# A change to a kernel

A Trainium2 kernel in raw Bass. Each change is traced through the code before it is run; then its result is given, and at the end why.

## The kernel

This version passes the check below. Parts that the changes do not touch are left out, as marked.

~~~python
from contextlib import ExitStack
import concourse.bass as bass
import numpy as np
from concourse import mybir
N, E, D, NREL, NH, HD = 3750, 120000, 256, 8, 4, 64
NB = 30
TAIL = N - (NB - 1) * 128
PAIRS = (E + NB * 255) // 256
CH = 2 * PAIRS
# ... lines 10 to 16 stand in the diff
GROUPS1 = [(k, min(G, END1 - k)) for k in range(0, END1, G)]
UNITS = [(k, 1) for k in range(G - (SLOTS - TWOS), G)] + [(k, 2) for k in range(G, END1, 2)]
ENT = 2 * NB + 3
ENDS = [(3 * i, 3 * i + 3, 3 * i + 4, 3 * i + 5, 3 * i + 6) for i in range(8)] + [
    (24, 26, 27, 28, 29), (26, 27, 29, 29, None), (27, NB, 30, None, None)]
ER, EC = 125, 960
PARTS = (slice(0, 112), slice(112, ER))
EP = E + 128
ROW0 = D + NH
WIDE = NREL * (ROW0 + NH)
CW = 424
FAR = 1048576.0
NEG = -1e30
CUT = 1e31
BIG = float(2.0**100)
F32, I32, BF16, FR = mybir.dt.float32, mybir.dt.int32, mybir.dt.bfloat16, mybir.dt.float32r
UPPER = -4096
ND = 5
CUTS = 15
SIGNS = 21
TURN = 25
EASED = 15
ALU = mybir.AluOpType
ACT = mybir.ActivationFunctionType
AX = mybir.AxisListType.X
VE, SE, SYE = mybir.EngineType.DVE, mybir.EngineType.Activation, mybir.EngineType.SP
def program(nc, x, src, dst, et, w0, al, ar, hb0, basis, comp, loopw, hb1, gam, bet, out):
    tab0 = nc.dram_tensor("tab0", [NB * 128 * NREL, ROW0], F32).ap()
    tab1 = nc.dram_tensor("tab1", [NB * 128 * NREL, D], F32).ap()
    w1d = nc.dram_tensor("w1d", [128, 2, 2048], F32).ap()
    xn = nc.dram_tensor("xn", [NB, 128, D], F32).ap()
    tab1p = tab1.rearrange("(q r) f -> q (r f)", r=NREL)
# ... lines 49 to 55 left out
    maskd = nc.dram_tensor("maskd", [6, KT, 4, 4, G], F32).ap()
    rtot = nc.dram_tensor("rtot", [ER], F32).ap()
    ctx = ExitStack()
    with ctx:
# ... lines 60 to 63 left out
        def over(name, shape, dt, at):
            return nc.alloc_sbuf_tensor_at(name, shape, dt, offset=at)[tuple(slice(None) for _ in shape)]
# ... lines 66 to 70 left out
        Z = sb("Z", [128, 2 * G * ROW0])
# ... lines 72 to 79 left out
        OHZ = sb("OHZ", [128, 2 * G * 128])
        OH = OHZ.rearrange("p (s k d) -> p s k d", s=2, d=128)
        ERB = ACC[:, 6656:6656 + NB * 32]
        DLB = OHZ[:, G * 128:].bitcast(BF16).rearrange("p (s k e) -> p s k e", s=2, e=128)
# ... lines 84 to 93 left out
        KI = sb("KI", [128, KT * 128], I32)
# ... lines 95 to 99 left out
        before, ident, after = IDX[:, 0:128], IDX[:, 1:129], IDX[:, 2:130]
# ... lines 101 to 131 left out
        kid = sb("kid", [128, KT])
# ... lines 133 to 156 left out
        ERG = sb("ERG", [128, G // 2, 96], BF16)
# ... lines 158 to 170 left out
        EV = sb("EV", [128, G * 4])
        E2 = sb("E2", [128, G * 4])
# ... lines 173 to 184 left out
        MC = sb("MC", [128, 2, KT])
# ... lines 186 to 205 left out
        def sort_if_needed(e):
# ... lines 207 to 225 left out
            def piece(i, second):
# ... lines 227 to 249 left out
                if second:
                    link(e.tensor_tensor(pos, cnt, rank, ALU.add))
                    link(e.tensor_copy(qn[:, 1:2], pos))
                    at = bass.IndirectOffsetOnAxis(ap=qn[:, 1:2], axis=0)
                    e.indirect_dma_start(sdst, at, dcf, None).then_inc(q_p[second], 16)
                    e.indirect_dma_start(skey, at, key, None).then_inc(q_p[second], 16)
# ... lines 256 to 298 left out
        s_sc, s_ty, s_es, s_oh, s_pick, s_eg = (sem(f"s_{n}") for n in ("sc", "ty", "es", "oh", "pick", "eg"))
# ... lines 300 to 303 left out
            sem(f"s_{n}") for n in ("sr", "pair", "add", "acc", "o1", "ge", "pl"))
        s_sg, s_ki = sem("s_sg"), sem("s_ki")
        o_dve, o_act, o_pool = (sem(f"o_{n}") for n in ("dve", "act", "pool"))
        d_x = [sem(f"d_x{i}") for i in range(6)]
        d_e = [sem(f"d_e{i}") for i in range(4)]
        d_w = [sem(f"d_w{i}") for i in range(4)]
        d_a = [sem(f"d_a{i}") for i in range(2)]
        d_m = sem("d_m")
        d_b = sem("d_b")
        d_key = sem("d_key")
        s_prm, s_xn, s_ht, s_own = (sem(f"s_{n}") for n in ("prm", "xn", "ht", "own"))
        d_xb, d_xn = ([sem(f"d_{n}{i}") for i in range(2)] for n in ("xb", "xn"))
        d_st = [sem(f"d_st{j}") for j in range(4)]
        d_back, d_hb = sem("d_back"), sem("d_hb")
        d_el = sem("d_el")
        d_w1 = sem("d_w1s")
        d_off = sem("d_off")
        d_dlt, d_qd, d_mk = (sem(f"d_{n}") for n in ("dlt", "qd", "mk"))
        d_tab = [sem(f"d_tab{i}") for i in range(2)]
        d_gm, d_gq = sem("d_gm"), sem("d_gq")
        d_dlb = [sem(f"d_dlb{i}") for i in range(2)]
        d_typ = sem("d_typ")
        d_ty = [sem(f"d_ty{i}") for i in range(2)]
        d_fe = [[sem(f"d_fe{i}{j}") for j in range(4)] for i in range(2)]
        d_wj = sem("d_wj")
        d_out = sem("d_out")
        d_rows = sem("d_rows")
        NG = len(GROUPS)
        full = (NB - 1) * 128
        XS = ((0, 2), (2, 6), (6, 14), (14, 22), (22, NB - 1))
        NORMS = [(0, 2), (2, 3), (3, 6)] + [(a, a + 3) for a in range(6, NB, 3)]
        NPAIR = CH // 2
# ... lines 336 to 341 stand in the diff
            return next(i for i, (a, c) in enumerate(NORMS) if b < c) + 1
        def hx_of(b, i):
            return HXA[:, i, b, :] if b < ND else HX[:, i, b % 2, :]
        def product_no(b, j):
            if b < ND:
                return 4 * b + j + 1 if j < 4 else 4 * ND + b + 1
            return 5 * b + j + 1
        def reuses_hx(b):
            return b >= ND + 2
        def pair_no(g, q):
            return (GROUPS[g][0] - PAD) // 2 + q
        def units_before(k):
            return sum(a < k for a, n in UNITS)
        def units_of(g):
            k0, n = GROUPS1[g]
            return range(units_before(k0), units_before(k0 + n))
        def quarters(g):
            return -(-GROUPS[g][1] // 8)
        def batch_no(g, c):
            return sum(quarters(i) for i in range(g)) + c // 8
        def halves(g):
            return 2 if GROUPS[g][1] > 4 else 1
        def scored(g, half):
            return sum(halves(i) for i in range(g)) + half + 1
        def all_scored(g):
            return scored(g, halves(g) - 1)
# ... lines 368 to 374 stand in the diff
            return 6 if 0 < g < NG - 2 else 4
        def landed(layer, g, k):
            if layer == 0:
                return d_fe[g % 2][0], sum(16 * GROUPS[i][1] for i in range(g % 2, g + 1, 2))
            before = sum(16 * GROUPS[i][1] for i in range(g % 2, NG, 2)) if k == 0 else 0
            return d_fe[g % 2][k], before + sum(16 * (part(i, c) == k) for i in range(g % 2, g + 1, 2) for c in range(GROUPS1[i][1])
                                               if not absent(GROUPS1[i][0] + c))
        def part(g, c):
            return c // 4 if g == len(GROUPS1) - 1 else c // 8
        def absent(k):
            return k < UNITS[0][0]
        def rows0(g):
            return FE[:, g % 2, 0:GROUPS[g][1], :]
        def rows1(g, k):
            return FE[:, g % 2, k, 0:D]
# ... lines 390 to 403 stand in the diff
            return PB[2 + j % 2 if r >= LATE else (0, 6, 7, 1)[j]]
        def own_bank(r):
            return PB[2 + r - LATE if r >= LATE else 0]
        def flipped(r):
            return HTL[max(r - LATE, 0)]
        def block_rows(e, engine, r, t):
            if r == NB - 1:
                return t[full:full + min(128, t.shape[0] - full)]
            at = nc.values_load_multi_w_load_instructions(
                nbi[0:1, r:r + 1], engines=[engine], min_val=0, max_val=(NB - 2) * 128, skip_runtime_bounds_check_because=
                "the table of ranks holds the numbers of blocks 0 to NB - 2, times 128")[1]
            return t[bass.ds(at[0], 128)]
        class Order:
            def __init__(self, own):
                self.own, self.count, self.past = own, {}, []
            def of(self, s=None):
                s = s or self.own
                self.count[s.num] = n = self.count.get(s.num, 0) + 1
                self.past = [(s, n), *self.past[:1]]
                return s, 1
            def last(self, k=1):
                return self.past[k - 1]
        def head_rows(n):
            return (lambda t: t.rearrange("p (h k) -> p h k", h=4),
                    lambda t: t.rearrange("p (h k) -> p h k", h=4)[:, :, 0],
                    lambda t: t.rearrange("p (h k) -> p h k", h=4)[:, :, n - 1])
        cgv, g0, m0, fz, fe, fm = (g4[:, i, :] for i in range(6))
        rings = (6, 7, 1, 0), (6, 7, 1, 2, 3)
        def bank(p):
            return PB[rings[0][p % 4] if p < NPAIR else rings[1][(p - NPAIR) % 5]]
        def features(t, j):
            return t[:, 2 * ROW0 * j:2 * ROW0 * (j + 1)].rearrange("p (r f) -> p r f", f=ROW0)[:, :, 0:D]
# ... lines 436 to 443 left out
        ctx.enter_context(nc.allow_non_contiguous_dma(reason="columns of at most 125 words"))
        block = ctx.enter_context(nc.Block())
        @block.sync
        def _(sp):
# ... lines 448 to 522 left out
            def load_targets(g):
                k0, n = GROUPS[g]
# ... lines 525 to 527 left out
            def load_types(g):
                k0, n = GROUPS[g]
# ... lines 530 to 533 left out
            def load_masks(g):
                k0, n = GROUPS[g]
                w = 4 // mask_loads(g)
                for h in range(0, 4, w):
                    sp.dma_start(MK[:, :, n * h:n * h + n * w],
                                 maskd[:, k0 // 128, k0 % 128 // G, h:h + w, k0 % G:k0 % G + n].rearrange("(o i) h k -> o i (h k)", o=1)).then_inc(d_gm, 16)
            def load_steps(g):
                k0, n = GROUPS[g]
# ... lines 542 to 554 left out
            def load_block(r):
                if r > 1:
                    sp.wait_ge(s_h, NB + r - 1)
                    sp.wait_ge(d_xn[r % 2], 16 * (r // 2))
                t = block_rows(sp, SYE, r, x)
                sp.dma_start(XB[0:t.shape[0], r % 2, :], t).then_inc(d_xb[r % 2], 16)
            def store_block(r):
                sp.wait_ge(s_xn, r + 1)
                sp.dma_start(xn[r], XB[:, r % 2, :]).then_inc(d_xn[r % 2], 16)
            def store_table(r):
                t = block_rows(sp, SYE, r, tab1p)
                for j in range(4):
                    sp.wait_ge(s_ev, moved(r, j))
                    sp.dma_start(t[:, 512 * j:512 * j + 512], ST1[:, j, :]).then_inc(d_st[j], 16)
            sp.wait_ge(s_mm, 5 * NB)
            sp.wait_ge(s_ev, 3 * NB)
            sp.wait_ge(d_el, 16 * ND)
            sp.wait_ge(d_w1, 32)
            for i in range(2):
                sp.wait_ge(d_tab[i], 16 * (NB // 2 + 2 * i))
            sp.wait_ge(s_h, NB)
            sp.dma_start(W1[:, :, :], w1d).then_inc(d_wj, 16)
            sp.dma_start(LWS[:, :, :], loopw.rearrange("(c p) o -> p c o", p=128)).then_inc(d_wj, 16)
            sp.dma_start(HB1[:, :], hb1.rearrange("(o n) -> o n", o=1)).then_inc(d_wj, 16)
            sp.dma_start(HB0[:, :], hb0.rearrange("(o n) -> o n", o=1).to_broadcast([128, D])).then_inc(d_hb, 16)
            sp.wait_ge(s_prm, 1)
            load_block(0)
            load_block(1)
            for g in range(NG):
                if g + 1 < NG:
                    sp.wait_ge(s_z, g + 1)
                    load_masks(g + 1)
                    sp.wait_ge(s_mx, g + 1)
                    load_steps(g + 1)
                if g + 2 < NG:
                    sp.wait_ge(s_sc, all_scored(g))
                    load_targets(g + 2)
                    sp.wait_ge(s_ty, all_scored(g))
                    load_types(g + 2)
                r = finished_in(g)
                if 0 <= r < LATE:
                    store_block(r)
                    load_block(r + 2)
                    store_table(r)
            sp.wait_ge(s_fx, NG)
# ... lines 600 to 611 stand in the diff
                sp.wait_ge(d_st[j], 16 * NB)
            sp.wait_ge(s_own, NB)
            for b in range(0, NB, 5):
                sp.dma_start(X[:, b:b + 5, :], xn[b:b + 5].rearrange("b p f -> p b f")).then_inc(d_back, 16)
            for b in range(NB):
                t = block_rows(sp, SYE, b, out)
                sp.wait_ge(s_pl, b + 1)
                sp.dma_start(t, X[0:t.shape[0], b, :]).then_inc(d_out, 16)
            sp.wait_ge(d_out, NB * 16)
        @block.gpsimd
        def _(pool):
            o = Order(o_pool)
            pool.memset(IDX[:, :], 0.0).then_inc(*o.of())
            pool.memset(MX[:, :], 0.0).then_inc(*o.of())
            pool.memset(ZR[:, :], 0.0).then_inc(*o.of())
            pool.memset(ones[:, :], 1.0).then_inc(*o.of())
            pool.memset(zer[:, :], 0.0).then_inc(*o.of())
            pool.memset(QQ[:, :], 0.0).then_inc(*o.of())
            pool.memset(sp4[:, :], 0.0).then_inc(*o.of())
            pool.memset(cnp[:, :], 0.0).then_inc(*o.of())
            pool.iota(iob[:, :], [[1, 128]], base=0, channel_multiplier=0,
                      allow_small_or_imprecise_dtypes=True).then_inc(*o.of())
            pool.iota(io30[:, :], [[1, NB]], base=0, channel_multiplier=0,
                      allow_small_or_imprecise_dtypes=True).then_inc(*o.of())
            pool.iota(key16[:, :], [[32, 4], [1, 4]], base=0, channel_multiplier=0,
                      allow_small_or_imprecise_dtypes=True).then_inc(*o.of())
            pool.iota(kid[:, :], [[128, KT]], base=0, channel_multiplier=1,
                      allow_small_or_imprecise_dtypes=True).then_inc(*o.of())
            pool.wait_ge(*o.last())
            pool.affine_select(out=ident[:, :], in_=ident[:, :], compare_op=ALU.not_equal, fill=1.0,
                               base=0, pattern=[[-1, 128]], channel_multiplier=1).then_inc(*o.of(s_const))
            pool.affine_select(out=MX[:, :], in_=MX[:, :], compare_op=ALU.not_equal, fill=1.0,
                               base=-127, pattern=[[-1, 128]], channel_multiplier=1).then_inc(*o.of())
            pool.affine_select(out=ZR[:, :], in_=ZR[:, :], compare_op=ALU.not_equal, fill=1.0,
# ... lines 646 to 681 left out
            for t in range(KT):
                at = bass.IndirectOffsetOnAxis(ap=offi[:, t:t + 1], axis=0)
                pool.indirect_dma_start(TD[:, t, :], None, sdst, at).then_inc(d_off, 16)
                pool.indirect_dma_start(TK[:, t, :], None, skey, at).then_inc(d_off, 16)
            pool.wait_ge(d_off, 16 * 2 * KT)
            relation_weights(1, range(7, NREL))
            def fetch(layer, g, tab, width):
                k0, n = (GROUPS, GROUPS1)[layer][g]
                for k in range(n):
# ... lines 691 to 702 left out
                    if layer and k % 8 == 0 and g >= 2:
                        pool.wait_ge(s_pair, NPAIR + units_before(k0 - 2 * G + k + (16 if g == len(GROUPS1) - 1 else 8)))
                    if layer and absent(k0 + k):
                        continue
                    at = bass.IndirectOffsetOnAxis(ap=KI[:, k0 + k:k0 + k + 1], axis=0)
                    to = FE[:, g % 2, k, 0:width] if layer else rows0(g)[:, k, :]
                    pool.indirect_dma_start(to, None, tab, at).then_inc(d_fe[g % 2][part(g, k) * layer], 16)
# ... lines 710 to 716 left out
            for g in range(NG):
                fetch(0, g, tab0, ROW0)
            pool.wait_ge(s_es, NG)
            for t in range(KT):
                at = bass.IndirectOffsetOnAxis(ap=offi1[:, t:t + 1], axis=0)
                pool.indirect_dma_start(TD[:, t, :], None, sdst, at).then_inc(d_off, 16)
                pool.indirect_dma_start(ERM[:, 128 * t:128 * t + 128], None, skey, at).then_inc(d_off, 16)
# ... lines 724 to 732 left out
        def _(dv):
# ... lines 734 to 738 left out
            dv.tensor_copy(pid[:, 0:1], kid[:, 0:1]).then_inc(*o.of())
# ... lines 740 to 803 left out
            def units_first():
# ... lines 805 to 819 left out
                on(dv.tensor_scalar(inc[:, :], inc[:, :], float(TWOS), None, ALU.min))
                on(dv.tensor_scalar(bse[:, :], bse[:, :], float(TWOS), None, ALU.min))
                on(dv.tensor_scalar(end61[:, twos], inc[:, :], float(G), None, ALU.add))
                on(dv.tensor_tensor(nbf[:, :], inc[:, :], bse[:, :], ALU.subtract))
                on(dv.tensor_scalar(bse[:, :], bse[:, :], float(G), None, ALU.add))
# ... lines 825 to 827 left out
                on(dv.tensor_tensor_scan(end61[:, ones_], nch[:, :], zer[:, :], float(UNITS[0][0]), ALU.add, ALU.add))
# ... lines 829 to 831 left out
                for i, end in ((0, UNITS[0][0]), (NB + 1, G), (ENT - 1, FAR)):
                    on(dv.memset(end61[:, i:i + 1], float(end)))
                    on(dv.memset(base61[:, i:i + 1], FAR))
                on(dv.tensor_tensor(t61, over_chunks(end61), kid[:, :].unsqueeze(2).to_broadcast([128, KT, ENT]), ALU.is_le))
# ... lines 836 to 851 left out
                on(dv.scalar_tensor_tensor(off1[:, :], kid[:, :], 128.0, off1[:, :], ALU.mult, ALU.add))
                on(dv.tensor_scalar(off1[:, :], off1[:, :], float(E), None, ALU.min))
# ... lines 854 to 872 left out
                on(dv.tensor_scalar(unit_at[:, 0:64], PB[5][0:KT, 384:512:2], float(ROW0), None, ALU.mult))
                on(dv.tensor_scalar(unit_at[:, 64:64 + G], PB[5][0:KT, 384:384 + G], float(ROW0), None, ALU.mult))
# ... lines 875 to 906 left out
                on(dv.tensor_tensor(gt29, down(inc), over_ranks(inc), ALU.is_gt))
                on(dv.tensor_reduce(nch[:, 0:NB - 1], gt29, AX, ALU.add))
                yield
                on(dv.tensor_tensor(is29, over_ranks(nch), down(io30), ALU.is_equal))
                on(dv.tensor_tensor(gt29, is29, over_ranks(inc), ALU.mult))
                on(dv.tensor_reduce(nbf[:, 0:NB - 1], gt29, AX, ALU.add))
                yield
                on(dv.tensor_tensor(gt29, is29, over_ranks(stt), ALU.mult))
                on(dv.tensor_reduce(rst[:, 0:NB - 1], gt29, AX, ALU.add))
                on(dv.tensor_copy(nbi[:, 0:NB - 1], nbf[:, 0:NB - 1]))
                on(dv.tensor_scalar(number, nbi[:, 0:NB - 1], 31, None, ALU.bitwise_and))
                on(dv.tensor_copy(prm[:, 0:NB - 1], number))
                on(dv.tensor_scalar(nbi[:, 0:NB - 1], nbi[:, 0:NB - 1], 5, None, ALU.arith_shift_right))
                on(dv.tensor_copy(rct[:, 0:NB - 1], nbi[:, 0:NB - 1]))
                on(dv.tensor_copy(rst[:, NB - 1:NB], stt[:, NB - 1:NB]))
                on(dv.tensor_copy(rct[:, NB - 1:NB], bse[:, NB - 1:NB]))
                dv.memset(prm[:, NB - 1:NB], NB - 1.0).then_inc(*o.of())
                yield
            def edge_counts():
                dv.wait_ge(*o.last(2))
                dv.memset(MK[0:1, 0:2, 0:KT], 0.0).then_inc(*o.of())
                dv.wait_ge(*o.last())
                dv.memset(MK[0:1, 0, 0:1], -1.0).then_inc(*o.of(s_minus))
                i = MA[:, 0, :].bitcast(I32)
                dv.wait_ge(*o.last())
                dv.tensor_copy(i, kid[:, :]).then_inc(*o.of())
                dv.wait_ge(*o.last())
                dv.tensor_scalar(i, i, G - 1, None, ALU.bitwise_and).then_inc(*o.of())
                dv.wait_ge(*o.last())
                dv.tensor_copy(MA[:, 1, :], i).then_inc(*o.of())
                dv.wait_ge(*o.last())
# ... lines 938 to 943 stand in the diff
                for i in range(4):
                    dv.wait_ge(d_e[i], 16 if i == 2 else 32)
                dv.wait_ge(*o.last(2))
                dv.scalar_tensor_tensor(KN, SN.bitcast(I32), 8.0, TN.bitcast(I32), ALU.mult, ALU.add).then_inc(*o.of(s_key))
                dv.wait_ge(*o.last(2))
                dv.tensor_copy(JN, DN.bitcast(I32)).then_inc(*o.of(s_key))
                dv.wait_ge(*o.last(2))
                dv.tensor_scalar(SN[0:1, 0:128], iob[0:1, :], 233.0, None, ALU.mult).then_inc(*o.of(s_pad))
                dv.wait_ge(*o.last(2))
                dv.memset(SN[0:1, 128:256], FAR).then_inc(*o.of(s_pad))
                yield
                for b in range(SIGNS, NB):
                    dv.wait_ge(*o.last())
                    dv.tensor_scalar(TN, JN, 128.0 * b, 0.0, ALU.is_lt, ALU.add,
                                     accum_out=cnp[0:ER, b:b + 1]).then_inc(*o.of())
                    if b + 1 < NB:
                        yield
                dv.wait_ge(*o.last())
                dv.tensor_copy(nxt[:, :], nxi[:, :]).then_inc(*o.of())
                dv.wait_ge(*o.last())
                dv.scalar_tensor_tensor(TN[:, 0:EC - 1], JN[:, 0:EC - 1], 0.0, JN[:, 1:EC], ALU.add, ALU.is_gt,
                                        accum_out=cnp[0:ER, 30:31]).then_inc(*o.of())
                dv.wait_ge(*o.last())
                dv.tensor_tensor(cnp[0:ER, 31:32], JN[:, EC - 1:EC], nxt[:, :], ALU.is_gt).then_inc(*o.of(s_cn))
                yield
                dv.wait_ge(s_cs, 1)
                dv.tensor_copy(stt[:, 0:NB], PB[5][:, 256:256 + NB]).then_inc(*o.of())
                dv.wait_ge(*o.last())
                dv.tensor_scalar(stt[:, 1:SIGNS], stt[:, 1:SIGNS], 0.5, E / 2.0, ALU.mult, ALU.add).then_inc(*o.of())
                dv.wait_ge(*o.last())
                dv.memset(stt[:, NB:NB + 1], float(E)).then_inc(*o.of())
# ... lines 975 to 987 left out
                dv.tensor_tensor_scan(inc[:, :], nch[:, :], zer[:, :], float(PAD), ALU.add, ALU.add).then_inc(*o.of())
# ... lines 989 to 992 left out
                kb = kid[:, :].unsqueeze(2).to_broadcast([128, KT, NB])
# ... lines 994 to 1011 left out
                dv.scalar_tensor_tensor(off[:, :], kid[:, :], 128.0, off[:, :], ALU.mult, ALU.add).then_inc(*o.of())
                dv.wait_ge(*o.last())
                dv.tensor_scalar(lo[:, :], kid[:, :], float(PAD), FAR, ALU.is_lt, ALU.mult).then_inc(*o.of())
# ... lines 1015 to 1017 left out
                dv.tensor_scalar(off[:, :], off[:, :], float(E), None, ALU.min).then_inc(*o.of())
# ... lines 1019 to 1025 left out
                dv.tensor_scalar(bkc[:, :], bk[:, :], float(NB - 1), None, ALU.min).then_inc(*o.of(s_bkc))
# ... lines 1027 to 1030 left out
                dv.tensor_scalar(b260[:, :], bkt[:, 0:128:2], float(ROW0), None, ALU.mult).then_inc(*o.of())
# ... lines 1032 to 1034 left out
            def masks():
# ... lines 1036 to 1055 left out
                dv.tensor_tensor(ga, gr, MC[:, 0, :], ALU.mult).then_inc(*o.of())
# ... lines 1057 to 1060 left out
                dv.tensor_tensor(gb, gb, MC[:, 1, :], ALU.mult).then_inc(*o.of())
# ... lines 1062 to 1070 left out
                dv.tensor_copy(MR, PB[5][0:48, 384:512].rearrange("p (g k) -> p g k", g=4).unsqueeze(2)
                               .to_broadcast([48, 4, 4, G])).then_inc(*o.of(s_mr))
# ... lines 1073 to 1095 left out
            for b in range(NB):
# ... lines 1097 to 1124 left out
                if b >= ND - 1:
                    next(counts, None)
# ... lines 1127 to 1142 left out
            def load_places(g):
                k0, n = GROUPS[g]
                at = nc.values_load_multi_w_load_instructions(
# ... lines 1146 to 1148 left out
                for i, v in enumerate(at):
                    places[pair_no(g, i)] = v
            def load_units(units):
                k0, n = UNITS[units[0]]
                a = k0 % 128 // 2 if n == 2 else 64 + k0
                at = nc.values_load_multi_w_load_instructions(
# ... lines 1155 to 1157 left out
                for u, v in zip(units, at):
                    places[u] = v
            def add(i, width, done):
                a = ACC[:, bass.ds(places[i], width)]
                previous = o.last()
                dv.wait_ge(s_pair, done + i + 1)
                dv.tensor_tensor(a, a, bank(done + i)[:, 0:width], ALU.add).wait_op(*previous, "sem-ge").then_inc(*o.of(s_add))
            def types(g):
                n = GROUPS[g][1]
# ... lines 1167 to 1172 left out
            def onehot0(g, c):
                k0, n = GROUPS[g]
# ... lines 1175 to 1177 left out
                dv.tensor_tensor(OH[:, 0, c:c + w, :], DL[:, k0 + c:k0 + c + w].unsqueeze(2).to_broadcast([128, w, 128]),
                                 (iob[:, :] if c and g == NG - 1 else lanes).unsqueeze(1).to_broadcast([128, w, 128]), ALU.is_equal).then_inc(*o.of(s_oh))
            def scale_rows(g, c):
                s, n = g % 2, GROUPS[g][1]
# ... lines 1182 to 1187 left out
            def attend(g):
                k0, n = GROUPS[g]
# ... lines 1190 to 1268 left out
            def rescale(g):
                at = places[pair_no(g, 0)]
                a = ACC[:, bass.ds(at, D)].rearrange("p (h d) -> p h d", h=4)
                den = ACC[:, bass.ds(dv.snap(at + D, min_val=D, max_val=(NB - 1) * ROW0 + D), 4)]
# ... lines 1273 to 1302 left out
                dv.wait_ge(s_sd, no)
                dv.reciprocal(rs[:, r:r + 1], sd[:, r:r + 1]).then_inc(*o.of())
                dv.wait_ge(*o.last())
                dv.scalar_tensor_tensor(nmr[:, r:r + 1], mv[:, r:r + 1, 0], -1.0, rs[:, r:r + 1], ALU.mult,
                                        ALU.mult).then_inc(*o.of(s_nm))
            lanes, shift, gamma = PB[5][:, 384:512], PB[0][:, 0:256], PB[5][:, 0:256]
            dv.wait_ge(*o.last())
            dv.tensor_copy(lanes, iob[:, :]).then_inc(*o.of())
            dv.wait_ge(*o.last())
            types(0)
            load_places(0)
            onehot0(0, 0)
            for g in range(NG):
                k0, n = GROUPS[g]
                q0 = pair_no(g, 0)
                begun, before = (added_in_turn(g - 1), GROUPS[g - 1][1] // 2) if g else (0, 0)
                steps = attend(g)
                next(steps)
                next(steps)
                cut = cuts(g)
                for q in range(begun, min(cut[0], before)):
                    add(q0 - before + q, ROW0, 0)
                next(steps)
                for q in range(cut[0], min(cut[1], before)):
                    add(q0 - before + q, ROW0, 0)
                next(steps)
                for q in range(cut[1], min(cut[2], before)):
                    add(q0 - before + q, ROW0, 0)
                next(steps, None)
                scale_rows(g, 0)
                for q in range(cut[2], before):
                    add(q0 - before + q, ROW0, 0)
# ... lines 1335 to 1342 stand in the diff
                    scale_rows(g, c)
                    if c == 8 or g == NG - 1:
                        for q in range(3 * (c // 8 - 1), 3 * (c // 8)):
# ... lines 1346 to 1353 stand in the diff
                    for c in range(8, n, 8):
# ... lines 1355 to 1366 stand in the diff
                dv.wait_ge(s_pt, VISITS + i + 1)
                dv.tensor_copy(KI[:, 512 * i:512 * i + 512], PB[6 + i][:, :]).then_inc(*o.of(s_ki))
            def onehot(g):
                k0, n = GROUPS1[g]
                if g >= 2:
                    dv.wait_ge(s_pair, NPAIR + units_before(k0 - G))
                dv.tensor_tensor(OH[:, g % 2, 0:n, :], DL[:, k0:k0 + n].unsqueeze(2).to_broadcast([128, n, 128]),
                                 lanes.unsqueeze(1).to_broadcast([128, n, 128]), ALU.is_equal).then_inc(*o.of(s_o1))
            dv.wait_ge(d_rows, 2 * 16)
            dv.wait_ge(*o.last())
            dv.wait_ge(s_kt, VISITS + 2)
            dv.tensor_copy(lanes, iob[:, :]).then_inc(*o.of())
            dv.tensor_copy(shift, rows[:, 3, :]).then_inc(*o.of())
            dv.tensor_copy(gamma, rows[:, 2, :]).then_inc(*o.of())
            dv.wait_ge(*o.last())
            onehot(0)
            onehot(1)
            def stats(a, b):
                for r in range(a, b):
                    dv.wait_ge(s_ge, r + 1)
                    dv.wait_ge(*o.last())
                    dv.bn_stats(st6[:, r, :], ACC[:, ROW0 * r:ROW0 * r + D]).then_inc(*o.of())
                    dv.wait_ge(*o.last())
                    dv.bn_aggr(mv[:, r, :], st6[:, r, :]).then_inc(*o.of())
                dv.wait_ge(*o.last())
                dv.tensor_scalar(ve[:, a:b], mv[:, a:b, 1], 1e-5, None, ALU.add).then_inc(*o.of(s_ve))
            def scaled(a, b, no):
                dv.wait_ge(s_sd, no)
                dv.wait_ge(*o.last())
                dv.reciprocal(rs[:, a:b], sd[:, a:b]).then_inc(*o.of())
                for r in range(a, b):
# ... lines 1398 to 1403 left out
            for g in range(len(GROUPS1)):
# ... lines 1405 to 1415 left out
                for i, (a, b, ready, at, then) in enumerate(ENDS):
                    if g == then:
                        scaled(a, b, FIN + NB + i)
                    if g == at:
                        stats(a, b)
            for i, (a, b, ready, at, then) in enumerate(ENDS):
                if at is None:
# ... lines 1423 to 1426 left out
        def _(ac):
# ... lines 1428 to 1505 left out
            def turned(g):
                d = DLB[:, g % 2, 0:GROUPS[g][1], :].rearrange("p k e -> p (k e)")
                ac.wait_ge(d_dlb[g % 2], 16 * (g // 2 + 1))
                ac.activation(d, d, ACT.Abs, bias=kid[:, 0:1], scale=-1.0).then_inc(*o.of())
                ac.wait_ge(*o.last())
                ac.activation(d, d, ACT.Relu, bias=ones[:, 0:1], scale=-1.0).then_inc(*o.of())
            def stage(g):
                k0, n = GROUPS[g]
                at = nc.values_load_multi_w_load_instructions(
# ... lines 1515 to 1519 left out
                for q in range(n // 2):
                    ac.activation(ERG[:, q, :].rearrange("p (i r) -> p i r", i=3), ER3[:, :, bass.ds(at[q], 32)],
                                  ACT.Copy).then_inc(*o.of(s_eg if q == n // 2 - 1 else None))
            def move_quarter(r, j):
                ac.wait_ge(s_mm, product_of(r, j))
# ... lines 1525 to 1530 left out
            def normed(r):
                root(r, r + 1, FIN + r)
                ac.wait_ge(s_nm, FIN + r)
                if r:
                    ac.wait_ge(s_tr, NB + r)
                ac.activation(H0[:, 1, :], XB[:, r % 2, :], ACT.Relu, bias=nmr[:, r:r + 1], scale=rs[:, r:r + 1]).then_inc(*o.of(s_h))
            def move_flipped(r):
                ac.wait_ge(s_tr, NB + r + 1)
                ac.activation(flipped(r)[:, :, :].rearrange("p c n -> p (c n)"), flip_bank(r)[:, 0:256], ACT.Copy).then_inc(*o.of(s_ht))
            turned(0)
            ac.wait_ge(s_er, 1)
            ac.wait_ge(s_blk, 1)
            stage(0)
            ac.wait_ge(s_w1p, 2)
            ac.wait_ge(s_mm, 5 * NB)
            ac.wait_ge(d_el, 16 * ND)
            ac.wait_ge(d_w1, 32)
            for i in range(2):
                ac.wait_ge(d_tab[i], 16 * (NB // 2 + 2 * i))
            for g in range(NG):
                k0, n = GROUPS[g]
                R = 4 * n
                if g + 1 < NG:
                    turned(g + 1)
                r = finished_in(g - 1)
                if r >= 0:
                    for j in range(4):
                        move_quarter(r, j)
                    move_own(r)
                if g + 1 < NG:
                    stage(g + 1)
                ac.wait_ge(s_z, g + 1)
                ac.activation(fe, fz, ACT.Exp).then_inc(*o.of(s_fx))
                ac.wait_ge(s_zr, g + 1)
                ac.activation(EX[0:R, :], ZR[0:R, :], ACT.Exp).then_inc(*o.of(s_xr))
                r = finished_in(g)
# ... lines 1567 to 1572 stand in the diff
                    normed(r + 1)
                move_quarter(r, 1)
                move_quarter(r, 2)
                if r + 1 < NB:
                    move_flipped(r + 1)
                move_quarter(r, 3)
            ac.wait_ge(s_oh, batch_no(NG - 1, G))
            for i in range(2):
                ac.wait_ge(s_pt, VISITS + i + 3)
                ac.activation(DL[:, 512 * i:512 * i + 512], PB[i][:, :], ACT.Copy).then_inc(*o.of(s_kt))
            for r in range(LATE, NB):
                move_own(r)
            ac.activation(dn4[:, 0, 0:1], ones[:, 0:1], ACT.Gelu).then_inc(*o.of())
            for i, (first, end, ready, at, then) in enumerate(ENDS):
                ac.wait_ge(s_add, added_by(ready))
                for r in range(first, end):
                    t = ACC[:, ROW0 * r:ROW0 * r + D]
                    ac.activation(t, t, ACT.Gelu).then_inc(*o.of(s_ge))
                root(first, end, FIN + NB + i)
        @block.tensor
        def _(pe):
            def flip(b):
                pe.wait_ge(s_h, b + 1)
                if b > 1:
                    pe.wait_ge(s_lo, b - 1)
                to = PB[6 + b % 2]
                pe.transpose(to[:, 0:128], H[:, b % 2, 0:128], ident[:, :])
                pe.transpose(to[:, 128:256], H[:, b % 2, 128:256], ident[:, :]).then_inc(s_tr, 1)
            def product(upper, lower, to, parts):
                for i, hx in enumerate((upper, lower)):
                    for c in range(2):
                        for u in range(2 - i):
                            last = pe.matmul(to, hx[:, 128 * c:128 * c + 128], parts[u](c),
                                             start=(i == 0 and c == 0 and u == 0), stop=(i == 1 and c == 1))
                last.then_inc(s_mm, 1)
            def columns(b, j):
                if b == 0:
                    pe.wait_ge(s_wh, 2 * j + 2)
                    pe.wait_ge(s_wx, 2 * j + 2)
                if b == ND and j == 0:
                    pe.wait_ge(s_wh, 11)
                    pe.wait_ge(s_wx, 11)
# ... lines 1615 to 1689 left out
            def scores(g, half):
                k0, n = GROUPS[g]
# ... lines 1692 to 1707 left out
            def select(g):
                n = GROUPS[g][1]
# ... lines 1710 to 1718 left out
            def late(g, a, b):
                for q in range(a, min(b, GROUPS[g][1] // 2)) if g >= 0 else ():
                    if q % 4 == 0:
                        pe.wait_ge(s_oh if q else s_sr, batch_no(g, 2 * q) + 1)
                        if q and g == NG - 1:
                            pe.wait_ge(s_sr, batch_no(g, 2 * q) + 1)
                    weigh(g, 2 * q, 2, ROW0, 0)
            def flip_block(r):
                pe.wait_ge(s_h, NB + r + 1)
                if r < LATE:
# ... lines 1729 to 1732 left out
            def block_products(r):
                pe.wait_ge(s_ht, r + 1)
                if r == 0:
                    pe.wait_ge(d_wj, 3 * 16)
                for j in range(4):
                    if r < LATE and j < 3:
                        pe.wait_ge(s_add, pair_no(r + 4, j + 2))
                    if r >= LATE and j > 1:
                        pe.wait_ge(s_ev, moved(r, j - 2))
                    elif r > LATE:
                        pe.wait_ge(s_ev, moved(r - 1, j + 2))
                    if LATE <= r < NB - 1 and j == 3:
                        flip_block(r + 1)
                    for c in range(2):
                        last = pe.matmul(quarter_bank(r, j)[:, :], flipped(r)[:, c, :], W1[:, c, 512 * j:512 * j + 512],
                                         start=(c == 0), stop=(c == 1))
                    last.then_inc(s_mm, 1)
            def own_product_of(r):
                h, to = flipped(r), own_bank(r)
                pe.wait_ge(s_ev, moved(r, 0) if r < LATE else moved(NB - 1, 3))
# ... lines 1753 to 1780 left out
            for g in range(NG):
                k0, n = GROUPS[g]
                R = 4 * n
                pe.wait_ge(s_e2, g + 1)
                pe.transpose(PB[4][0:R, 0:128], E2[:, 0:R], ident[:, :]).then_inc(s_et, 1)
                late(g - 1, early(g - 1), 8)
                pe.wait_ge(s_pk, g + 1)
                pe.transpose(PB[5][0:1, 0:R], PK[0:R, 0:1], ident[0:R, 0:R])
                pe.transpose(PB[5][0:1, 128:128 + R], PK[0:R, 1:2], ident[0:R, 0:R]).then_inc(s_row, 1)
                late(g - 1, 8, 9)
                pe.wait_ge(s_cf, g + 1)
                pe.matmul(PB[4][0:R, 256:257], CF[:, 0, 0:R], ones[0:1, 0:1], start=True, stop=True)
                pe.matmul(PB[4][0:R, 257:258], CF[:, 1, 0:R], ones[0:1, 0:1], start=True, stop=True).then_inc(s_cc, 1)
                late(g - 1, 9, 13)
                pe.wait_ge(s_xr, g + 1)
                pe.transpose(PB[5][:, 256:256 + R], EX[0:R, :], ident[0:R, 0:R]).then_inc(s_wt, 1)
                if g:
                    pe.wait_ge(s_fm1, g)
                    pe.matmul(PB[4][:, 400:404], OH[0:1, 0, 0, :], fm, start=True, stop=True).then_inc(s_ff, 1)
                late(g - 1, 13, 16)
                if g + 1 < NG:
                    scores(g + 1, 0)
                late(g, 0, 3)
                if g + 1 < NG and halves(g + 1) > 1:
                    scores(g + 1, 1)
                late(g, 3, 4)
                r = finished_in(g)
                if 0 <= r < LATE:
                    flip_block(r)
                    block_products(r)
                if g + 1 < NG:
                    select(g + 1)
                if 0 <= r < LATE:
                    own_product_of(r)
# ... lines 1815 to 1826 stand in the diff
            turn_back(lambda t: TD[:, t, :], (PB[0], PB[1]))
            for r in range(LATE, NB):
                own_product_of(r)
            pe.wait_ge(s_ki, 2)
            pe.wait_ge(s_kt, VISITS + 2)
            pe.wait_ge(s_own, NB)
            for g in range(len(GROUPS1)):
                pe.wait_ge(s_o1, g + 1)
                for u in units_of(g):
                    k, n = UNITS[u]
                    if u == units_of(g)[0] or part(g, k % G) != part(g, k % G - 1):
                        pe.wait_ge(*landed(1, g, part(g, k % G)))
                    weigh(g, k % G, n, D, g % 2)
_INS = ['x', 'src', 'dst', 'edge_type_8', 'L0_gnn_conv_weights', 'L0_gnn_attn_l', 'L0_gnn_attn_r', 'L0_gnn_h_bias',
        'L1_gnn_basis', 'L1_gnn_comp', 'L1_gnn_loop_w', 'L1_gnn_h_bias', 'L1_gnn_ln_gamma', 'L1_gnn_ln_beta']
def kernel(**inputs):
    import concourse.bacc as _bacc
    from concourse.bass_utils import run_bass_kernel_spmd as _run
    nc = _bacc.Bacc("TRN2", target_bir_lowering=False, num_devices=1)
    arrays, args = {}, []
    for name in _INS:
        a = np.asarray(inputs[name])
        if name == 'L0_gnn_conv_weights':
            a = a.transpose(2, 0, 1, 3).reshape(D, NREL * D)
        a = np.ascontiguousarray(a)
        arrays[f"in_{name}"] = a
        args.append(nc.dram_tensor(f"in_{name}", a.shape, mybir.dt.from_np(a.dtype), kind="ExternalInput").ap())
    o = nc.dram_tensor("out_0", (N, D), F32, kind="ExternalOutput").ap()
    program(nc, *args, o)
    r = _run(nc, [arrays], core_ids=[0])
    return r.results[0]["out_0"]
~~~

## The check

Each version is built for the chip and then run in the instruction-level simulator with its race detector on. The run must end, and the outputs must be finite and agree with the reference within bounds. A version can fail by a data race, a semaphore race, a deadlock, NaN or inf, wrong values, a read of memory that it has not written, or a refusal by the build. The simulator fills memory that was never written with NaN and refuses most reads of bytes that still belong to an earlier tile. The race detector takes semaphore waits and drains, with what follows from them, as order. Queue order serves between TensorE's matmuls and transposes, except in the row-tile case below; on another engine it does not order a compute instruction's write after an earlier compute instruction's read, whatever the distance. It also counts as data races, when nothing orders them, two engines on one PSUM bank and 32-partition quadrant, reads included; two matmuls from different row tiles of one tiling mode into one bank and quadrant; and two Pool instructions in which different Q7 cores both read or both write the same 16 partitions, the cores being counted from each operand's start partition. A wait on an engine's compute instruction covers its earlier compute instructions. Most reads of SBUF or PSUM bytes last written under another tensor's name are refused, padding included.

## Change 1, to the kernel above

~~~diff
--- before.py
+++ after.py
@@ -10,7 +10,8 @@
 G = 32
 KT = -(-CH // 128)
 PAD = KT * 128 - CH
-GROUPS = [(PAD, G - PAD)] + [(k, G) for k in range(G, KT * 128, G)]
+CUT0 = KT * 128 - G // 2
+GROUPS = [(PAD, G - PAD)] + [(k, G) for k in range(G, KT * 128 - G, G)] + [(CUT0 - G // 2, G // 2), (CUT0, G // 2)]
 SLOTS = E // 128 + NB
 TWOS = (SLOTS - NB) // 2 * 2
 END1 = G + TWOS
@@ -336,6 +337,7 @@
         NUNIT = len(UNITS)
         FIN = len(NORMS) + 1
         VISITS = KT // 2
+        LATE = NB - 2
         def x_of(k):
             return next((i for i, (a, b) in enumerate(XS) if k < b), len(XS))
         def norm_of(b):
@@ -368,7 +370,7 @@
         def mask_loads(g):
             return 1 if GROUPS[g][1] == G else 4
         def added_in_turn(g):
-            return 0 if GROUPS[g][1] <= 8 else 9 if g == NG - 1 else 4
+            return 0 if GROUPS[g][1] <= 8 else 3 if g == NG - 1 else 4
         def cuts(g):
             return 5, 8, 11
         def early(g):
@@ -390,14 +392,13 @@
         def added_by(g):
             return NPAIR + units_before(GROUPS1[g][0] + GROUPS1[g][1])
         def finished_in(g):
-            return g - 4
+            return g - 4 if g < LATE + 4 else -1
         def product_of(r, j):
-            return 5 * NB + (5 * r if r < finished_in(NG - 1) else 4 * r + finished_in(NG - 1)) + j + 1
+            return 5 * NB + (5 * r if r < LATE else 4 * r + LATE) + j + 1
         def own_product(r):
-            return product_of(r, 4) if r < finished_in(NG - 1) else product_of(NB, 0) + r - finished_in(NG - 1)
+            return product_of(r, 4) if r < LATE else product_of(NB, 0) + r - LATE
         def moved(r, j):
             return 3 * NB + 4 * r + j + 1
-        LATE = finished_in(NG - 1)
         def flip_bank(r):
             return PB[4 if r >= LATE else 1]
         def quarter_bank(r, j):
@@ -600,12 +601,9 @@
             for i, t in ((2, gam), (3, bet)):
                 sp.dma_start(rows[:, i, :], t.rearrange("(o n) -> o n", o=1).to_broadcast([128, D])).then_inc(d_rows, 16)
             store_block(LATE)
-            load_block(LATE + 2)
             store_block(LATE + 1)
             store_table(LATE)
-            store_block(LATE + 2)
             store_table(LATE + 1)
-            store_table(LATE + 2)
             for i in range(2):
                 sp.wait_ge(d_xn[i], 16 * NB // 2)
             for j in range(4):
@@ -938,6 +936,9 @@
                 dv.tensor_scalar(MC[:, 0, :], MA[:, 1, :], 0.0, None, ALU.is_gt).then_inc(*o.of())
                 dv.wait_ge(*o.last(2))
                 dv.tensor_scalar(MC[:, 1, :], MA[:, 1, :], G - 1.0, None, ALU.is_lt).then_inc(*o.of())
+                for i, at in ((0, CUT0), (1, CUT0 - 1)):
+                    dv.wait_ge(*o.last(2))
+                    dv.scalar_tensor_tensor(MC[:, i, :], kid[:, :], float(at), MC[:, i, :], ALU.not_equal, ALU.mult).then_inc(*o.of())
                 dv.wait_ge(*o.last(2))
                 dv.tensor_scalar(inc[:, :], io30[:, :], 128.0, -0.5, ALU.mult, ALU.add).then_inc(*o.of(s_key))
                 yield
@@ -1335,8 +1336,7 @@
                 if g:
                     rescale(g)
                 norm = finish(finished_in(g)) if finished_in(g) >= 0 else iter(())
-                if g + 1 < NG:
-                    next(norm, None)
+                next(norm, None)
                 for c in range(8, n, 8):
                     if g == NG - 1:
                         onehot0(g, c)
@@ -1346,8 +1346,10 @@
                             add(q0 + q, ROW0, 0)
                     elif c == 16:
                         add(q0 + 3, ROW0, 0)
-                    if c == 8 and g + 1 < NG:
+                    if c == 8:
                         next(norm, None)
+                if n == G // 2 and g + 1 < NG:
+                    add(q0 + 3, ROW0, 0)
                 if g + 1 < NG:
                     types(g + 1)
                 if g + 1 < NG:
@@ -1355,12 +1357,9 @@
                         onehot0(g, c)
                     onehot0(g + 1, 0)
                     load_places(g + 1)
-            next(norm, None)
             for q in range(added_in_turn(NG - 1), GROUPS[NG - 1][1] // 2):
                 add(pair_no(NG - 1, q), ROW0, 0)
-                if q == added_in_turn(NG - 1):
-                    next(norm, None)
-            for r in range(LATE + 1, NB):
+            for r in range(LATE, NB):
                 for _ in finish(r):
                     pass
             for i in range(2):
@@ -1567,6 +1566,8 @@
                 if r >= 0:
                     normed(r)
                     move_flipped(r)
+            normed(LATE)
+            move_flipped(LATE)
             for r in range(LATE, NB):
                 move_quarter(r, 0)
                 if r + 1 < NB:
@@ -1815,12 +1816,10 @@
                     pe.wait_ge(s_own, r + 1)
                 if g + 1 < NG:
                     late(g, 4, early(g))
-            late(NG - 1, 4, 14)
+            late(NG - 1, 4, 16)
             flip_block(LATE)
-            late(NG - 1, 14, 16)
             block_products(LATE)
             block_products(LATE + 1)
-            block_products(LATE + 2)
             pe.wait_ge(s_loc, 4)
             pe.wait_ge(s_add, NPAIR)
             turn_back(lambda t: ERM[:, 128 * t:128 * t + 128], (PB[6], PB[7]))
~~~

### Trace

1. The diff, hunk by hunk.
   - GROUPS: the last 32-chunk group is split into two of 16. CUT0 is new.
   - LATE becomes the constant `NB - 2` = 28.
   - `added_in_turn` of the last group goes from 9 to 3.
   - `finished_in` returns -1 from g = LATE + 4 on. `product_of` and `own_product` use LATE.
   - SP tail: one `load_block`, one `store_block` and one `store_table` are removed.
   - DVE `edge_counts`: two ops on MC[:, 0] and MC[:, 1].
   - DVE loop: both `next(norm, None)` lose their `g + 1 < NG` guard. A new `add(q0 + 3, ROW0, 0)` serves 16-chunk groups.
   - DVE tail: the norm steps go, and `finish` runs from LATE.
   - ACT: `normed(LATE)` and `move_flipped(LATE)` after the loop.
   - PE tail: `late(NG - 1, 4, 16)`, and two `block_products` instead of three.

2. Numbers. PAIRS = 127650 // 256 = 498, CH = 996, KT = 8, PAD = 28. Old GROUPS: (28, 4) and 31 groups of 32, so NG = 32 and LATE = 27. New: (28, 4), 30 groups of 32 (k0 = 32 to 960), then (992, 16) and (1008, 16). NG = 33, CUT0 = 1008. The pairs still add up: 2 + 30·16 + 8 + 8 = 498 = NPAIR.

3. MC ops. The two earlier writes are A (MC[:, 0]) and B (MC[:, 1]). Does the i = 0 op read before A lands? `o.last(2)` is A there, and is B for i = 1, so each read follows its write. Chunk 1008 loses its link backwards and chunk 1007 its link forwards, which is the new boundary. The operands are a [128, 8] SBUF tile and a float immediate, with `kid` written by Pool's iota and already read by DVE. Legal and ordered.

4. `load_masks` for n = 16 makes four loads. For g = 31 it reads maskd[:, 7, 3, h, 0:16], for g = 32 [.., 16:32]. Both stay in bounds. The waiters on d_gm are left out.

5. DVE adds. For g = 31: the c = 8 trip does q = 0, 1, 2, then the new line does q = 3, so four, matching `added_in_turn(31)` = 4. At g = 32, `range(4, min(5, 8))` and `range(5, min(8, 8))` give 4 to 7; the later ranges are empty. g = 32 adds 0 to 2 in its own turn, and the tail adds 3 to 7. Every pair is added once.

6. PE at g = 31: `block_products(27)` waits `s_add` up to pair_no(31, 4) = 486, which needs q = 3. The new add supplies it in that turn, and the norm steps before it need ACT's `normed(27)`. At g = 32 `late(31, 4, 8)` issues four pairs whose banks were freed by adds 482 to 485. No cycle here.

7. Blocks. r = 27 is finished at g = 31 with all pairs below 482 added. Is it complete by then? If the blocks hold about 4096 edges, 16 or 17 pairs each, 28 of them take at most about 476. It is then complete.

8. SP. The r = 27 trip issues `load_block(29)`, so block 29 is loaded and block 30 does not exist. The stores run 0 to 27 in the loop, then 28 and 29: d_st still reaches 16·NB. ACT calls `normed` for 0 to 27 in the loop, 28 after it, and 29 in the late loop, in the order `finish` waits for. PE's `flip_block` calls follow the same order.

9. Semaphore counts that depend on group sizes. `onehot0` increments s_oh once per batch of 8 chunks, numbered by `batch_no(g, c)` = sum of `quarters(i)` below g, plus c // 8. In the old version the total was 1 + 31·4 = 125. In the new one it is 1 + 30·4 + 2 + 2 = 125 as well.

10. Who waits on that total? ACT, after its late loop: `ac.wait_ge(s_oh, batch_no(NG - 1, G))`. In the old version that was (1 + 30·4) + 32 // 8 = 121 + 4 = 125, exactly the total. In the new version NG - 1 = 32: quarters of groups 0 to 31 sum to 1 + 120 + 2 = 123, and G // 8 is still 4, so the wait is for 127. The last group now has only two batches.

11. Can anything else raise s_oh to 127? The layer-1 `onehot` increments s_o1 and `scale_rows` belongs to s_sr. Extra increments hidden ahead of the last batch would break PE's waits `batch_no(g, 2 * q) + 1`, which treat s_oh as the plain batch count. In the loop, group 32 calls `onehot0(32, 0)` and `onehot0(32, 8)` only, because `range(8, 16, 8)` has one trip. The count stops at 125.

12. What hangs behind it: ACT never reaches the DL copies (s_kt), nor `move_own(28)`. DVE waits at `dv.wait_ge(s_kt, VISITS + 2)` and SP at `sp.wait_ge(s_own, NB)`, so nothing ends. ACT's queue is FIFO, so nothing later there can pass the wait.

13. Remaining places. Layer 1's first fetch fills FE slot 0, last used by group 32 now that parity has flipped. The layer-0 waits in `fetch` are left out, and the hang does not depend on them. `landed` sums over GROUPS by parity and adapts itself.

14. Weighing: the boundary, the adds, the norms and the stores are consistent. The unchanged ACT wait asks for 127 from a semaphore that stops at 125, on every schedule. The forecast is a run that never ends, with ACT stuck after its late loop.

Verdict before the run: it deadlocks (chance of passing: 4 in 100).

### Result

The version deadlocked.

~~~text
DeadlockException: Deadlock detected!
simulate(): machine quiescent with 10 timeline(s) still parked — deadlock:
  The program has branches, so an instruction said to be still to come may never run.
  Core 0: ACT is stuck at I-26945 (EventSemaphore, just before kernel.py:1583): s_oh (Sem155) is 125 and must be >= 127. Everything found on this core that adds to it has run; DVE I-17348 (TensorTensor, kernel.py:1179) is the last in program order.
  Core 0: SP is stuck at I-1668 (DMACopy, kernel.py:613): s_own (Sem207) is 28 and must be >= 30. ACT I-26950 (Activation, kernel.py:1529) would add 1, but comes 3 instructions after I-26945, where ACT is stuck; 1 more instruction would add to it.
  Core 0: PE is stuck at I-32846 (EventSemaphore, just before kernel.py:1648): s_kt (Sem144) is 4 and must be >= 6. ACT I-26946 (Activation, kernel.py:1583) would add 1, but comes 1 instruction after I-26945, where ACT is stuck; 1 more instruction would add to it.
  Core 0: PL is stuck at I-6120 (RegisterMove, just before kernel.py:707): s_pair (Sem174) is 498 and must be >= 505. PE I-32848 (Matmult, kernel.py:1648) would add 1, but comes 2 instructions after I-32846, where PE is stuck; 498 more instructions would ad
~~~

## Trying a fix

Step 10 found this fault: ACT's line asks s_oh for 127, where DVE ends at 125. The SP, PE and PL lines show its followers, s_own, s_kt and s_pair. The repair must pass `GROUPS[NG - 1][1]`, 16, for `G`, giving 123 + 2 = 125.

~~~diff
--- before.py
+++ after.py
@@ -1578,5 +1578,5 @@
                     move_flipped(r + 1)
                 move_quarter(r, 3)
-            ac.wait_ge(s_oh, batch_no(NG - 1, G))
+            ac.wait_ge(s_oh, batch_no(NG - 1, GROUPS[NG - 1][1]))
             for i in range(2):
                 ac.wait_ge(s_pt, VISITS + i + 3)
~~~

The wait becomes 125, the increment of the last `onehot0`, so ACT still overwrites DL only after its last layer-0 read. The s_kt and s_own increments behind it can then run. The risk is what the hang hid: the later bank and FE reuse, and the values across the new boundary at chunk 1008, whose mask and step lines are partly left out. The printed counts agree, so a pass is more likely than not. Chance of passing: 72 in 100.

The patched version passed the check.

The run confirms that with a wait for 125 ACT passes to the DL copies and all values agree; it was not run on a chip. The patch cures the fault: it corrects the count, adds no order, and gives up neither an overlap nor a part of the change. "The repair must pass `GROUPS[NG - 1][1]`" is too strong: `G // 2`, also 16, gives the same 125. No other printed wait shows the slip.

## Why change 1 failed

The rule is that a wait for at least a count must not ask for more than the program's increments supply. The numbers 127 and 125 come from the code's own arithmetic in `quarters` and `batch_no` and from its calls of `onehot0`. Before the change the last group had 32 chunks, so the constant `G` in ACT's wait was its true size, and that equality protected the line. A chip would hang as well, since no instruction supplies the two missing increments (not run).

The trace in hindsight. The forecast of a deadlock was right. Steps 9 to 11 decided it and hold.

Step 12's consequence is borne out for SP; the printed part of the message does not show the DVE wait that the step names, and it shows PE, which the step does not name, parked as well. Step 7 rests on a guess about the inputs, and steps 4 and 13 touch left-out lines for d_gm and the fetch waits. The patched version changes only the wait and passes, so the doubts about the mask loads, the MC edits and the added pairs are settled for this check and its inputs, in the simulator only.

To carry over. When a group changes size, recompute every wait that counts its batches, in the loop or after it and above all where a fixed constant such as `G` stands for the size, and compare it with the increments actually issued.
